# Gated cross-attention, then a top-two mixture of experts with shared expert

A Trainium2 kernel in raw Bass, and a series of changes to it. Each change is traced through the code, then its result is given.

The kernel takes tokens in groups of two 128-row blocks and runs a software pipeline of STEPS steps over them: normalisation, keys and queries split into bf16 pieces, scores, softmax, values, residual, second normalisation, routing and dispatch. TensorE multiplies into PSUM, ScalarE and Vector evacuate and transform, GpSimd takes powers, third pieces and indirect DMAs, and SP moves most of the remaining data. The dispatched rows then go through the experts tile by tile in a loop of TURN tiles per trip, while a shared expert is computed in chunks of four blocks, and both results are added into x_all before it is stored. Every engine has its own instruction stream, and named semaphores with counts of the form g + 1 order the writers and readers of each buffer. Small buffers are reused per group or by g % 2, so a writer of a later group must be ordered behind the readers of an earlier one.

## The inputs

The reference program's inputs, by name, type and shape:

~~~text
x: float32 [16, 128, 256]
ctx_768: float32 [16, 128, 192]
mask_BxS_bk0: bool [16, 128]
g_xattn: float32 [1]
g_ffn: float32 [1]
L0_xattn_Wq: float32 [256, 256]
L0_xattn_Wkv: float32 [512, 192]
L0_ffn_w_router: float32 [256, 8]
L0_ffn_fc1_w: float32 [8, 256, 512]
L0_ffn_fc2_w: float32 [8, 256, 256]
L0_ffn_gate_w: float32 [256, 512]
L0_ffn_up_w: float32 [256, 512]
L0_ffn_down_w: float32 [512, 256]
~~~

## The kernel

This version passes the check below. Parts that the changes do not touch are left out, as marked.

~~~python
from contextlib import ExitStack
import numpy as np
import concourse.bass as bass
from concourse import mybir
ALU = mybir.AluOpType
ACT = mybir.ActivationFunctionType
F32 = mybir.dt.float32
F32R = mybir.dt.float32r
BF16 = mybir.dt.bfloat16
I32 = mybir.dt.int32
U32 = mybir.dt.uint32
U8 = mybir.dt.uint8
AX_X = mybir.AxisListType.X
P = 128
HEADS = 16
HD = 16
PIECES = 6
VW = 32
NV = 96
K_ROWS = [(0, 0), (0, 1), (0, 2), (1, 3), (1, 4), (2, 5)]
Q_ROWS = [(0, 0), (0, 3), (0, 5), (1, 1), (1, 4), (2, 2)]
TURN = 8
CLAMPED = "the tables are clamped to this range on the chip"
HEAD = 5
EPS = 1e-5
TWO_ONES = float(np.array([0x3F803F80], np.uint32).view(np.float32)[0])
class Tile:
    def __init__(self, i, c):
        self.i, self.c = i, c
    def n(self, plus=0):
        return self.c + plus if isinstance(self.i, int) else self.i * TURN + (self.c + plus)
    def laps(self, d, more=0):
        const = 16 * ((self.c + d) // 4 + more)
        return const if isinstance(self.i, int) else self.i * (4 * TURN) + const
    def since(self, first):
        return not isinstance(self.i, int) or self.c >= first
def build_program(nc, x, ctx_t, mask, gates, wq, wk, wv, w_router, fc1, fc2, gate_w, up_w, down_w, out):
    T, D = x.shape
    B = T // P
    G = B // 2
    TG = 2 * P
    KC = ctx_t.shape[0]
    E = w_router.shape[2]
    FI = fc1.shape[2] // 2
    ISH = gate_w.shape[2]
    R = T + P
    NULL_ROW = E * R
    NT = (2 * T + E * (P - 1)) // P
    ROW = D + 2
    CH = 4
    NCH = B // CH
    NJ = ISH // P
    xs = nc.dram_tensor("dispatched", (NULL_ROW + P, ROW), F32, kind="Internal").ap()
    ys = nc.dram_tensor("expert_rows", (2 * T, D), F32, kind="Internal").ap()
# ... lines 55 to 57 left out
    with ExitStack() as es:
        start = {}
        def sb(name, shape, dt=F32):
            start[name] = (nc.sbuf_base + 31) // 32 * 32
            return es.enter_context(nc.sbuf_tensor(name, shape, dt))
        def over(name, place, shape, words=0):
            return nc.alloc_sbuf_tensor_at(name, shape, F32R, offset=start[place] + 4 * words)
        def sem(name):
            return es.enter_context(nc.semaphore(name))
# ... lines 67 to 163 left out
        fc2_hi, fc2_lo = over("fc2_hi", "row_s", [P, 2 * E, D]), over("fc2_lo", "fc2_s", [P, 2 * E, D])
        assert start["row_s"] + 4 * 2 * E * D <= start["att_1"] + 4 * D
        gate_hi, gate_lo = over("gate_hi", "work", [P, 2, ISH]), over("gate_lo", "gate_s", [P, 2, ISH])
        up_hi, up_lo = over("up_hi", "work", [P, 2, ISH], 2 * ISH), over("up_lo", "up_s", [P, 2, ISH])
# ... lines 168 to 188 left out
        ps = es.enter_context(nc.psum_tensor("ps", [P, 8, 512], F32))
        ps_s = ps[:, 0:2, :].rearrange("p b (h t) -> p (b h) t", h=4)
        ps_t = ps[:, 2:4, :].rearrange("p b (h t) -> p (b h) t", h=4)
        ps_o = ps[:, 4, :]
        ps_kq = ps[:, 5, :]
        ps_v = ps[:, 6, :]
        ps_c = ps[:, 7, :]
        ps_x = ps_c.rearrange("p (k t) -> p k t", k=2)
        ps_m = ps_c[0:3 * HEADS, 256:256 + P // 2].bitcast(BF16)
        sums_0 = [ps[:, 5 + t // 2, D * (t % 2):D * (t % 2) + D] for t in range(CH)]
        sums = [ps[:, 4 + t, 0:D] for t in range(CH)]
        names = """x_in0 x_in1 x_rest ctx_in0 ctx_in1 wq_in wk_in wv_in kones_ok small_in wr_in ffn_in fc1_in fc2_in
            const_ok tanh_ok gates_done zero_row_ok v_ones_ok wr_ok
            ln1_var rs1_ok nm_ok xn_ok xnt_done xnt_ok k_done q_done v_done v_ok
            k1_ok k2_ok k3_ok q1_ok q2_ok q3_ok kr_ok qr_ok qst0 qst1 kst0 kst1
            s_done00 s_done01 s_done10 s_done11 max_ok00 max_ok01 max_ok10 max_ok11 pieces_ok0 pieces_ok1
            maxt_done0 maxt_done1 maxt_ok0 maxt_ok1 rows_in0 rows_in1
            st_done00 st_done01 st_done10 st_done11 probs_ok00 probs_ok01 probs_ok10 probs_ok11
            pv_done00 pv_done01 pv_done10 pv_done11 ot_ok0 ot_ok1 ot_done0 ot_done1 o_read0 o_read1
            ln2_var0 ln2_var1 rs2_ok0 rs2_ok1 xn2_ok0 xn2_ok1 dup_ok0 dup_ok1
            x2t_done xt_ok router_done lg_read dif_ok ex_ok oh_ok w_ok pos_done pos_read slots_ok cum_ok
            scat0 scat1 table_ok pad_out dve_link pool_link
            gu0_done hid0_ok gu_done sil_ok hid_ok down_done base_ok
            tile_in0 tile_in1 tile_in2 tile_in3 xst_done xst_ok h_done silm_ok act_ok actt_done actt_ok y_done y_ok
            dst_ok ysc0 ysc1 ysc2 ysc3 y_in0 y_in1 y_added sig_ok out_done
            fhi_ok flo_ok high_ok low_ok xlo_ok prod_ok hhi_ok f2hi_ok f2lo_ok ahi_ok""".split()
        S = {n: sem(n) for n in names}
        def four(name):
            return [[S[f"{name}{j}{h}"] for h in range(2)] for j in range(2)]
        def two(name):
            return [S[f"{name}{j}"] for j in range(2)]
        x_in0, x_in1, x_rest = S["x_in0"], S["x_in1"], S["x_rest"]
        wq_in, wk_in, wv_in, kones_ok = S["wq_in"], S["wk_in"], S["wv_in"], S["kones_ok"]
        small_in, wr_in, ffn_in, fc1_in, fc2_in = S["small_in"], S["wr_in"], S["ffn_in"], S["fc1_in"], S["fc2_in"]
        const_ok, tanh_ok, gates_done, zero_row_ok = S["const_ok"], S["tanh_ok"], S["gates_done"], S["zero_row_ok"]
        v_ones_ok, wr_ok, ln1_var, rs1_ok = S["v_ones_ok"], S["wr_ok"], S["ln1_var"], S["rs1_ok"]
        xn_ok, xnt_done, xnt_ok = S["xn_ok"], S["xnt_done"], S["xnt_ok"]
        k_done, q_done, v_done, v_ok = S["k_done"], S["q_done"], S["v_done"], S["v_ok"]
        k_ok, q_ok = [S["k1_ok"], S["k2_ok"], S["k3_ok"]], [S["q1_ok"], S["q2_ok"], S["q3_ok"]]
        kr_ok, qr_ok, nm_ok = S["kr_ok"], S["qr_ok"], S["nm_ok"]
        gu0_done, hid0_ok = S["gu0_done"], S["hid0_ok"]
        ctx_in, qst, kst, rows_in, scat = two("ctx_in"), two("qst"), two("kst"), two("rows_in"), two("scat")
        s_done, max_ok, st_done, probs_ok, pv_done = (four("s_done"), four("max_ok"), four("st_done"),
                                                      four("probs_ok"), four("pv_done"))
        pieces_ok, maxt_done, maxt_ok = two("pieces_ok"), two("maxt_done"), two("maxt_ok")
        ot_ok, ot_done, o_read, ln2_var = two("ot_ok"), two("ot_done"), two("o_read"), two("ln2_var")
        rs2_ok, xn2_ok, dup_ok = two("rs2_ok"), two("xn2_ok"), two("dup_ok")
        x2t_done, xt_ok, router_done, lg_read = S["x2t_done"], S["xt_ok"], S["router_done"], S["lg_read"]
        dif_ok, ex_ok, oh_ok, w_ok = S["dif_ok"], S["ex_ok"], S["oh_ok"], S["w_ok"]
        pos_done, pos_read, slots_ok, cum_ok = S["pos_done"], S["pos_read"], S["slots_ok"], S["cum_ok"]
        table_ok, pad_out = S["table_ok"], S["pad_out"]
        dve_link, pool_link = S["dve_link"], S["pool_link"]
        gu_done, sil_ok, hid_ok, down_done, base_ok = (S["gu_done"], S["sil_ok"], S["hid_ok"], S["down_done"],
                                                       S["base_ok"])
        tile_in = [S[f"tile_in{r}"] for r in range(4)]
        ysc = [S[f"ysc{r}"] for r in range(4)]
        y_got = [S["y_in0"], S["y_in1"]]
        xst_done, xst_ok, h_done, silm_ok, act_ok = (S["xst_done"], S["xst_ok"], S["h_done"], S["silm_ok"],
                                                     S["act_ok"])
        actt_done, actt_ok, y_done, y_ok, dst_ok = (S["actt_done"], S["actt_ok"], S["y_done"], S["y_ok"],
                                                    S["dst_ok"])
        fhi_ok, flo_ok, high_ok, low_ok = S["fhi_ok"], S["flo_ok"], S["high_ok"], S["low_ok"]
# ... lines 251 to 253 left out
        def held(eng, value):
            return value if isinstance(value, int) else eng.to_reg(value)
        STEPS = G + 6
        BANKS_0 = [(5, 6), (0, 1)]
        BANKS_1 = [(2, 3), (0, 1)]
        def live(g):
            return 0 <= g < G
        def expert_steps(eng, body, load=None):
            def run(i, c, n):
                values = load(i, c, n) if load else None
                for r in range(n):
                    body(Tile(i, c + r), *([values[r]] if load else []))
            turns = (NT - HEAD) // TURN
            run(0, 0, HEAD)
            with eng.Fori(0, turns) as i:
                run(i, HEAD, TURN)
            run(0, HEAD + TURN * turns, NT - HEAD - TURN * turns)
        block = es.enter_context(nc.Block())
        @block.sync
        def _(sp):
            sp.dma_start(x_all[:, 0:2, :], x_view[:, 0:2, :]).then_inc(x_in0, 16)
            def load_ctx(g):
                if g >= 2:
                    sp.wait_ge(k_done, g - 1)
                    sp.wait_ge(v_done, g - 1)
                sp.dma_start(ctx_s[:, g % 2], ctx_t[:, :, TG * g:TG * g + TG]).then_inc(ctx_in[g % 2], 16)
            def stack_free(g):
                if g >= 2:
                    for j in range(2):
                        for h in range(2):
                            sp.wait_ge(st_done[j][h], g - 1)
            def stack_k(g, piece):
                sp.wait_ge(k_ok[piece], g + 1)
                for p, row in K_ROWS:
                    if p == piece:
                        sp.dma_start(k_st[row:PIECES * HD:PIECES, g % 2].rearrange("p h t -> p (h t)"),
                                     k_pc[:, p, :]).then_inc(kst[g % 2], 16)
            def stack_q(g, piece):
                sp.wait_ge(q_ok[piece], g + 1)
                for p, row in Q_ROWS:
                    if p == piece:
                        sp.dma_start(q_st[row:PIECES * HD:PIECES, g % 2].rearrange("p h t -> p (h t)"),
                                     q_pc[:, p, :]).then_inc(qst[g % 2], 16)
            def max_rows(g, j):
                sp.wait_ge(maxt_ok[j], g + 1)
                if g >= 2:
                    sp.wait_ge(st_done[j][0], g - 1)
                    sp.wait_ge(st_done[j][1], g - 1)
                sp.dma_start(q_st[PIECES * HD:PIECES * HD + 3, g % 2, :, P * j:P * j + P],
                             mx_t[:, j, :]).then_inc(rows_in[j], 16)
            for s in range(STEPS):
# ... lines 305 to 314 left out
                if s == 0:
                    sp.dma_start(mask_u[:, :], mask).then_inc(small_in, 16)
                    sp.dma_start(gate_r[:, :], gates).then_inc(small_in, 16)
                    sp.dma_start(wv_s[:, :, :], wv).then_inc(wv_in, 16)
                    sp.dma_start(x_all[:, 2:4, :], x_view[:, 2:4, :]).then_inc(x_in1, 16)
                    sp.wait_ge(wr_ok, 1)
                    sp.dma_start(wr_s[:, :, 0:E], w_router).then_inc(wr_in, 16)
                    sp.dma_start(x_all[:, 4:B, :], x_view[:, 4:B, :]).then_inc(x_rest, 16)
                if live(s - 1):
                    stack_free(s - 1)
# ... lines 325 to 339 left out
            def first_rows(i, c, n):
                at = base_i[0:1, c:c + n] if isinstance(i, int) else base_i[0:1, bass.ds(i * TURN + c, n)]
                return nc.values_load_multi_w_load_instructions(
                    at, engines=[mybir.EngineType.SP], min_val=0, max_val=NULL_ROW,
                    skip_runtime_bounds_check_because=CLAMPED)[1]
            def load_tile(t, row):
                r = t.c % 4
                if t.since(4):
                    sp.wait_ge(xst_done, t.n(-3))
                    sp.wait_ge(dst_ok, t.n(-3))
                sp.dma_start(xs_in[:, r, :], xs[bass.ds(row, P), :]).then_inc(tile_in[r], 16)
            expert_steps(sp, load_tile, lambda i, c, n: first if c == 0 else first_rows(i, c, n))
            for r in range(4):
                sp.wait_ge(ysc[r], 16 * len(range(r, NT, 4)))
            for c in range(NCH):
# ... lines 355 to 360 left out
                sp.dma_start(out_view[:, CH * (c - 2):CH * (c - 1), :],
                             x_all[:, CH * (c - 2):CH * (c - 1), :]).then_inc(out_done, 16)
            sp.wait_ge(y_added, NCH - 1)
            sp.dma_start(out_view[:, B - 2 * CH:B - CH, :], x_all[:, B - 2 * CH:B - CH, :]).then_inc(out_done, 16)
            for t in range(CH):
                sp.wait_ge(base_ok, B - CH + t + 1)
                sp.dma_start(out_view[:, B - CH + t, :], x_all[:, B - CH + t, :]).then_inc(out_done, 16)
            sp.wait_ge(out_done, 16 * (NCH - 1 + CH))
        @block.gpsimd
        def _(pool):
            nc.gpsimd.memset(wr_s[:, :, :], 0.0).then_inc(wr_ok, 1)
            nc.gpsimd.memset(ident[:, :], 0.0).then_inc(pool_link, 1)
            nc.gpsimd.memset(ident_b[:, :], 0.0).then_inc(pool_link, 1)
            nc.gpsimd.memset(before[:, :], 1.0).then_inc(pool_link, 1)
            nc.gpsimd.memset(tri_f[:, :, :], 1.0).then_inc(pool_link, 1)
            nc.gpsimd.memset(mhalf[:, :], -0.5).then_inc(pool_link, 1)
            pool.wait_ge(pool_link, 5)
            nc.gpsimd.affine_select(out=ident[:, :], in_=ident[:, :], compare_op=ALU.not_equal, fill=1.0,
                                    base=0, pattern=[[-1, P]], channel_multiplier=1).then_inc(const_ok, 1)
            nc.gpsimd.affine_select(out=ident_b[:, :], in_=ident_b[:, :], compare_op=ALU.not_equal, fill=1.0,
                                    base=0, pattern=[[-1, P]], channel_multiplier=1).then_inc(const_ok, 1)
            nc.gpsimd.affine_select(out=before[:, :], in_=before[:, :], compare_op=ALU.is_gt, fill=0.0,
                                    base=0, pattern=[[1, P]], channel_multiplier=-1).then_inc(const_ok, 1)
            nc.gpsimd.affine_select(out=tri_f[:, :, :], in_=tri_f[:, :, :], compare_op=ALU.is_ge, fill=0.0,
                                    base=0, pattern=[[1, 8], [-1, 8]], channel_multiplier=0).then_inc(const_ok, 1)
            nc.gpsimd.iota(e_i[:, :], pattern=[[1, 8]], base=0, channel_multiplier=0).then_inc(const_ok, 1)
            nc.gpsimd.iota(t_i[:, :], pattern=[[1, NT]], base=0, channel_multiplier=0).then_inc(const_ok, 1)
            nc.gpsimd.iota(dest_i[:, :], pattern=[[-2, 2], [-1, 2]], base=2 * T,
                           channel_multiplier=-2 * B).then_inc(const_ok, 1)
            nc.gpsimd.memset(zrow[:, :], 0.0).then_inc(zero_row_ok, 1)
            pool.wait_ge(zero_row_ok, 1)
            nc.gpsimd.dma_start(xs[NULL_ROW:NULL_ROW + P, :], zrow[:, :]).then_inc(scat[1], 16)
            def power1(b0, b1, count):
                pool.wait_ge(ln1_var, count)
                nc.gpsimd.tensor_tensor(rs1[:, b0:b1], ve1[:, b0:b1], mhalf[:, b0:b1], ALU.pow).then_inc(rs1_ok, 1)
            def power2(g, j):
                pool.wait_ge(ln2_var[j], g + 1)
                nc.gpsimd.tensor_tensor(rs2[:, g % 2, j:j + 1], ve2[:, g % 2, j:j + 1], mhalf[:, 0:1],
                                        ALU.pow).then_inc(rs2_ok[j], 1)
            def dispatch(g):
                pool.wait_ge(slots_ok, g + 1)
                pool.wait_ge(w_ok, g + 1)
                pool.wait_ge(dup_ok[0], g + 1)
                pool.wait_ge(dup_ok[1], g + 1)
                for m in range(4):
                    nc.gpsimd.indirect_dma_start(
                        xs, bass.IndirectOffsetOnAxis(slot_u[:, g % 2, m:m + 1], 0), row_s[:, g % 2, m, :], None,
                        bounds_check=NULL_ROW + P - 1, oob_is_err=False).then_inc(scat[g % 2], 16)
            def third(g, taken, rest, second, out, ready):
                pool.wait_ge(second, g + 1)
                if g:
                    pool.wait_ge(taken[(g - 1) % 2], 96 * ((g - 1) // 2 + 1))
                nc.gpsimd.tensor_tensor(out[:, 2, :], rest, out[:, 1, :], ALU.subtract).then_inc(ready, 1)
            power1(0, 2, 1)
            power1(2, 4, 2)
            for s in range(STEPS):
                if live(s - 3):
                    power2(s - 3, 0)
                if live(s - 5):
                    dispatch(s - 5)
                if live(s - 3):
                    power2(s - 3, 1)
                if live(s):
                    third(s, kst, k_rest, k_ok[1], k_pc, k_ok[2])
                if s == 0:
                    power1(4, B, 3)
                if live(s):
                    third(s, qst, q_rest, q_ok[1], q_pc, q_ok[2])
            def low_half(low, w, high):
                nc.gpsimd.tensor_tensor(low, w, high.bitcast(F32), ALU.subtract).then_inc(low_ok, 1)
            def scatter(t):
                r = t.c % 4
                tiles = held(pool, t.n(1))
                pool.wait_ge(pool_link, 5)
                pool.wait_ge(y_ok, tiles)
                pool.wait_ge(dst_ok, tiles)
                nc.gpsimd.indirect_dma_start(
                    ys, bass.IndirectOffsetOnAxis(dst_u[:, r:r + 1], 0), y_out[:, r, :], None,
                    bounds_check=2 * T - 1, oob_is_err=False).then_inc(ysc[r], 16)
                if isinstance(t.i, int) and t.c in (1, 3):
                    c = 2 + t.c // 2
                    tokens = slice(CH * P * c, CH * P * (c + 1))
                    pool.wait_ge(high_ok, c + 2)
                    low_half(xt_lo[:, :, tokens], xt_all[:, :, tokens], xt_hi[:, 2 * c - 4:2 * c - 2, :])
            for n, (low, w, high) in enumerate(((gate_lo, gate_s, gate_hi), (up_lo, up_s, up_hi),
                                                (down_lo, down_s, down_hi))):
                pool.wait_ge(gu_done, NJ)
                pool.wait_ge(flo_ok, E)
                if n == 2:
                    pool.wait_ge(down_done, 2 * CH)
                pool.wait_ge(high_ok, n + 1)
                low_half(low[:, :, :], w[:, :, :], high[:, :, :])
            expert_steps(pool, scatter)
        @block.scalar
        def _(sa):
            sa.dma_start(wk_s[:, :, :, :], wk).then_inc(wk_in, 16)
            sa.dma_start(wq_s[:, :, :, :], wq).then_inc(wq_in, 16)
            def load_experts(e):
                sa.dma_start(fc1_s[:, 2 * e:2 * e + 2, :], fc1[:, 2 * e:2 * e + 2, :]).then_inc(fc1_in, 16)
                sa.dma_start(fc2_s[:, 2 * e:2 * e + 2, :], fc2[:, 2 * e:2 * e + 2, :]).then_inc(fc2_in, 16)
            def norm1(g):
                sa.wait_ge(nm_ok, min(g + 1, 3))
                if g:
                    sa.wait_ge(xnt_done, g)
                for j in range(2):
                    b = 2 * g + j
                    nc.scalar.activation(xn[:, j, :], x_all[:, b, :], ACT.Identity, bias=nm1[:, b:b + 1],
                                         scale=rm1[:, b:b + 1]).then_inc(xn_ok, 1)
            def first(g, done, taken, out, ready):
                sa.wait_ge(done, g + 1)
                if g:
                    sa.wait_ge(taken[(g - 1) % 2], 96 * ((g - 1) // 2 + 1))
                nc.scalar.activation(out[:, 0, :], ps_kq, ACT.Copy).then_inc(ready, 1)
            def second(g, rest_ok, rest, out, ready):
                sa.wait_ge(rest_ok, g + 1)
                nc.scalar.activation(out[:, 1, :], rest, ACT.Copy).then_inc(ready, 1)
            def normed_t(g):
                sa.wait_ge(xnt_done, g + 1)
                if g:
                    sa.wait_ge(q_done, g)
                nc.scalar.activation(xn_t[:, :, :], ps_v.rearrange("p (k t) -> p k t", k=2),
                                     ACT.Copy).then_inc(xnt_ok, 1)
            def values_in(g):
                sa.wait_ge(v_done, g + 1)
                if g == 0:
                    sa.wait_ge(v_ones_ok, 1)
                    sa.wait_ge(tanh_ok, 1)
                if g >= 2:
                    sa.wait_ge(pv_done[0][1], g - 1)
                    sa.wait_ge(pv_done[1][1], g - 1)
                dst = v_s[:, g % 2].rearrange("p j (h e) -> p j h e", e=VW)[:, :, :, 0:HD]
                nc.scalar.activation(dst, ps_v.rearrange("p (j h e) -> p j h e", j=2, h=HEADS), ACT.Copy,
                                     scale=tg[:, 0:1]).then_inc(v_ok, 1)
            def max_t(g, j):
                sa.wait_ge(maxt_done[j], g + 1)
                if g:
                    sa.wait_ge(rows_in[j], 16 * g)
                nc.scalar.activation(mx_t[:, j, :], ps_m, ACT.Copy).then_inc(maxt_ok[j], 1)
            def exp(g, j, h):
                sa.wait_ge(st_done[j][h], g + 1)
                if g:
                    sa.wait_ge(pv_done[j][h], g)
                nc.scalar.activation(probs[:, 2 * j + h], ps_t, ACT.Exp, scale=HD ** -0.5
                                     ).then_inc(probs_ok[j][h], 1)
            def heads_out(g, j):
                sa.wait_ge(pv_done[j][1], g + 1)
                if j:
                    sa.wait_ge(ot_done[0], g + 1)
                elif g:
                    sa.wait_ge(ot_done[1], g)
                nc.scalar.activation(ot_s[:, :], ps_o, ACT.Copy).then_inc(ot_ok[j], 1)
            def second_row(g, j):
                sa.wait_ge(xn2_ok[j], g + 1)
                nc.scalar.activation(row_s[:, g % 2, 2 * j + 1, 0:D], row_s[:, g % 2, 2 * j, 0:D],
                                     ACT.Copy).then_inc(dup_ok[j], 1)
            def tokens_t(g):
                sa.wait_ge(x2t_done, g + 1)
                nc.scalar.activation(xt_all[:, :, TG * g:TG * g + TG], ps_x, ACT.Copy).then_inc(xt_ok, 1)
            def second_score(g):
                sa.wait_ge(dif_ok, g + 1)
                nc.scalar.activation(ex[:, :, :], dif[:, :, :], ACT.Exp).then_inc(ex_ok, 1)
            def high_of_fc1(e):
                sa.wait_ge(fc1_in, 16 * E)
                nc.scalar.activation(fc1_hi[:, 2 * e:2 * e + 2, :], fc1_s[:, 2 * e:2 * e + 2, :],
                                     ACT.Copy).then_inc(fhi_ok, 1)
            def gate_tanh(j):
                sa.wait_ge(gu0_done, j + 1)
                if j >= 2:
                    sa.wait_ge(hid0_ok, j - 1)
                nc.scalar.activation(sig_0[:, j % 2], ps[:, BANKS_0[j % 2][0], :], ACT.Tanh, scale=0.5
                                     ).then_inc(sig_ok, 1)
# ... lines 532 to 587 left out
            def gate_silu(c, j, bank):
                sa.wait_ge(gu_done, (c - 1) * NJ + j + 1)
                if c == 1 and j < 2:
                    sa.wait_ge(hid0_ok, NJ)
                else:
                    sa.wait_ge(hid_ok, (c - 1) * NJ + j - 1)
                nc.scalar.activation(sil_sh[:, j % 2], ps[:, bank, :], ACT.Silu).then_inc(sil_ok, 1)
            def high_half(out, w):
                nc.scalar.activation(out, w, ACT.Copy).then_inc(high_ok, 1)
            gate_silu(1, 0, BANKS_1[0][0])
            gate_silu(1, 1, BANKS_1[1][0])
# ... lines 599 to 602 left out
            for e in range(E):
                nc.scalar.activation(fc2_hi[:, 2 * e:2 * e + 2, :], fc2_s[:, 2 * e:2 * e + 2, :],
                                     ACT.Copy).then_inc(f2hi_ok, 1)
            high_half(gate_hi[:, :, :], gate_s[:, :, :])
            gate_silu(1, 2, BANKS_1[0][0])
# ... lines 608 to 610 left out
            def rows_in_halves(t, d):
                par = (t.c + d) % 2
                sa.wait_ge(xst_done, t.n(d + 1))
                if t.since(2 - d):
                    sa.wait_ge(h_done, t.n(d - 1))
                nc.scalar.activation(xs_hi[:, par],
                                     ps[:, par, 0:2 * P].rearrange("p (k t) -> p k t", k=2),
                                     ACT.Copy).then_inc(xst_ok, 1)
            def expert_silu(t, d):
                par = (t.c + d) % 2
                sa.wait_ge(h_done, t.n(d + 1))
                if t.since(2 - d):
                    sa.wait_ge(act_ok, t.n(d - 1))
                nc.scalar.activation(sil[:, par], ps[:, 2 + par, 0:FI], ACT.Silu).then_inc(silm_ok, 1)
            def expert_y(t, d):
                r = (t.c + d) % 4
                sa.wait_ge(y_done, t.n(d + 1))
                if t.since(4 - d):
                    sa.wait_ge(ysc[r], t.laps(d))
                nc.scalar.activation(y_out[:, r, :], ps[:, 5 + r % 2, 0:D], ACT.Copy,
                                     scale=wt[:, r:r + 1]).then_inc(y_ok, 1)
# ... lines 632 to 647 left out
            for c in range(2, NCH):
                for j in range(NJ):
# ... lines 650 to 652 left out
                    if j == 0:
                        sa.wait_ge(down_done, c * CH)
                    nc.scalar.activation(hid_hi[:, j, :], sil_sh[:, j % 2], ACT.Copy).then_inc(hhi_ok, 1)
        @block.vector
        def _(ve):
            links = [0]
            def link(ins):
                links[0] += 1
                ins.then_inc(dve_link, 1)
                ve.wait_ge(dve_link, links[0])
            def relink():
                if links[0]:
                    ve.wait_ge(dve_link, links[0])
                    ve.sem_clear(dve_link)
                    links[0] = 0
# ... lines 668 to 670 left out
            def stats(b0, b1):
                for b in range(b0, b1):
                    nc.vector.bn_stats(st1[:, b, :], x_all[:, b, :]).then_inc(dve_link, 1)
                links[0] += b1 - b0
                ve.wait_ge(dve_link, links[0])
# ... lines 676 to 678 left out
                ve.wait_ge(dve_link, links[0])
                nc.vector.tensor_scalar(ve1[:, b0:b1], mv1[:, b0:b1, 1], EPS, None, ALU.add).then_inc(ln1_var, 1)
            def first_norm(b0, b1, count):
                ve.wait_ge(rs1_ok, count)
                link(nc.vector.tensor_tensor(rm1[:, b0:b1], rs1[:, b0:b1], mask_f[:, b0:b1], ALU.mult))
                nc.vector.scalar_tensor_tensor(nm1[:, b0:b1], mv1[:, b0:b1, 0], -1.0, rm1[:, b0:b1],
                                               ALU.mult, ALU.mult).then_inc(nm_ok, 1)
            def gated(j):
                ve.wait_ge(sig_ok, j + 1)
                link(nc.vector.scalar_tensor_tensor(sig_0[:, j % 2], sig_0[:, j % 2], 1.0,
                                                    ps[:, BANKS_0[j % 2][0], :], ALU.add, ALU.mult))
                nc.vector.scalar_tensor_tensor(hid_0[:, j, :], sig_0[:, j % 2], 0.5, ps[:, BANKS_0[j % 2][1], :],
                                               ALU.mult, ALU.mult).then_inc(hid0_ok, 1)
            def rest(g, whole, high, low, last, out, ready):
                ve.wait_ge(high, g + 1)
                if g:
                    ve.wait_ge(last, g)
                nc.vector.tensor_tensor(out, whole, low[:, 0, :], ALU.subtract).then_inc(ready, 1)
            def maxima(g, j, h):
                ve.wait_ge(s_done[j][h], g + 1)
                if g:
                    ve.wait_ge(pieces_ok[j], g)
                nc.vector.reduce_max(mx[:, j, 8 * h:8 * h + 8], ps_s, AX_X).then_inc(max_ok[j][h], 1)
            def pieces(g, j):
                ve.wait_ge(max_ok[j][0], g + 1)
                ve.wait_ge(max_ok[j][1], g + 1)
                if g:
                    ve.wait_ge(maxt_done[j], g)
                link(nc.vector.tensor_scalar(mx_pc[:, j, 0, :], mx[:, j, :], -1.0, None, ALU.mult))
                link(nc.vector.scalar_tensor_tensor(mx_rest[:, :], mx[:, j, :], -1.0, mx_pc[:, j, 0, :],
                                                    ALU.mult, ALU.subtract))
                link(nc.vector.tensor_copy(mx_pc[:, j, 1, :], mx_rest[:, :]))
                nc.vector.tensor_tensor(mx_pc[:, j, 2, :], mx_rest[:, :], mx_pc[:, j, 1, :],
                                        ALU.subtract).then_inc(pieces_ok[j], 1)
            atts = [att[:, :], att_1[:, :]]
            def attended(g, j):
                ve.wait_ge(ot_done[j], g + 1)
                o = ps_o.rearrange("p (h e) -> p h e", e=VW)
                link(nc.vector.reciprocal(rsum[:, :], o[:, :, HD]))
                nc.vector.tensor_tensor(atts[j].rearrange("p (h e) -> p h e", e=HD), o[:, :, 0:HD],
                                        rsum[:, :].unsqueeze(2).broadcast_to([P, HEADS, HD]),
                                        ALU.mult).then_inc(o_read[j], 1)
            def residual(g, j):
                ve.wait_ge(o_read[j], g + 1)
                xb = x_all[:, 2 * g + j, :]
                link(nc.vector.tensor_tensor(xb, xb, atts[j], ALU.add))
                link(nc.vector.bn_stats(st2[:, :], xb))
                link(nc.vector.bn_aggr(mv2[:, g % 2, j, :], st2[:, :]))
                nc.vector.tensor_scalar(ve2[:, g % 2, j:j + 1], mv2[:, g % 2, j, 1:2], EPS, None, ALU.add
                                        ).then_inc(ln2_var[j], 1)
            def norm2(g, j):
                ve.wait_ge(rs2_ok[j], g + 1)
                if g >= 1:
                    ve.wait_ge(scat[g % 2], 64 * (g // 2) + 16 * (g % 2))
                nc.vector.tensor_scalar(row_s[:, g % 2, 2 * j, 0:D], x_all[:, 2 * g + j, :], mv2[:, g % 2, j, 0:1],
                                        rs2[:, g % 2, j:j + 1], ALU.subtract, ALU.mult).then_inc(xn2_ok[j], 1)
            def logits(g):
                ve.wait_ge(router_done, g + 1)
                nc.vector.tensor_copy(lg[:, :, :], ps_c[:, 0:2 * NV].rearrange("p (j e) -> p j e", j=2)[:, :, 0:8]
                                      ).then_inc(lg_read, 1)
            def choice(g):
                ve.wait_ge(lg_read, g + 1)
# ... lines 741 to 751 left out
                ve.wait_ge(cum_ok, g + 1)
                link(nc.vector.tensor_tensor(cnt[:, :, :], oh[:, :, 0, :], oh[:, :, 1, :], ALU.add))
                nc.vector.tensor_tensor(cum[:, 1, :], cum[:, 0, :], cnt[:, 0, :], ALU.add).then_inc(oh_ok, 1)
            def places(g):
                ve.wait_ge(pos_done, g + 1)
                nc.vector.tensor_tensor(slot[:, :, :], ps_c[:, 192:208].rearrange("p (j e) -> p j e", j=2),
                                        er_f[:, :].unsqueeze(1).broadcast_to([P, 2, 8]), ALU.add
                                        ).then_inc(pos_read, 1)
                ve.wait_ge(pos_read, g + 1)
# ... lines 761 to 765 left out
                nc.vector.tensor_copy(slot_u[:, g % 2, :], slot_f[:, :]).then_inc(slots_ok, 1)
                nc.vector.tensor_tensor(cum[:, 0, :], cum[:, 1, :], cnt[:, 1, :], ALU.add).then_inc(cum_ok, 1)
            def weights(g):
                ve.wait_ge(ex_ok, g + 1)
                link(nc.vector.tensor_scalar(den[:, :, :], ex[:, :, :], 1.0, None, ALU.add))
                link(nc.vector.reciprocal(sc1[:, :, :], den[:, :, :]))
                if g >= 1:
# ... lines 773 to 778 left out
                link(nc.vector.tensor_copy(row_s[:, g % 2, :, D], dest_f[:, :]))
                nc.vector.tensor_scalar(dest_f[:, :], dest_f[:, :], -4.0, None, ALU.add).then_inc(w_ok, 1)
                ve.wait_ge(w_ok, g + 1)
            link(nc.vector.memset(v_s[:, :, :, :], 0.0))
# ... lines 783 to 848 left out
            def sum_and_add(c, at, banks):
                for t in range(CH):
                    ve.wait_ge(down_done, c * CH + t + 1 if c >= 1 else (t | 1) + 1)
                    xb = x_all[:, at + t, :] if isinstance(at, int) else x_all[:, bass.ds(at + t, 1), :].rearrange(
                        "p a d -> p (a d)")
                    nc.vector.scalar_tensor_tensor(xb, banks[t], tg[:, 1:2], xb, ALU.mult, ALU.add
                                                   ).then_inc(base_ok, 1)
            def times(c, j):
                ve.wait_ge(sil_ok, j + 1)
                nc.vector.tensor_tensor(hid_1[:, j, :], ps[:, BANKS_1[j % 2][1], :], sil_sh[:, j % 2], ALU.mult
                                        ).then_inc(hid_ok, 1)
            times(1, 0)
            ve.wait_ge(pos_done, G)
            link(nc.vector.tensor_copy(c_f[:, :], ps_c[0:1, 224:232]))
            nc.vector.tensor_tensor(pad_f[:, :], er_f[0:1, :], c_f[:, :], ALU.add).then_inc(dve_link, 1)
            links[0] += 1
            link(nc.vector.tensor_scalar(c_up[:, :], c_f[:, :], float(P - 1), None, ALU.add))
# ... lines 866 to 885 left out
            def low_of_fc1(e):
                ve.wait_ge(fhi_ok, e + 1)
                nc.vector.tensor_tensor(fc1_lo[:, 2 * e:2 * e + 2, :], fc1_s[:, 2 * e:2 * e + 2, :],
                                        fc1_hi[:, 2 * e:2 * e + 2, :].bitcast(F32), ALU.subtract).then_inc(flo_ok, 1)
            def low_of_fc2(e):
                ve.wait_ge(f2hi_ok, e + 1)
                nc.vector.tensor_tensor(fc2_lo[:, 2 * e:2 * e + 2, :], fc2_s[:, 2 * e:2 * e + 2, :],
                                        fc2_hi[:, 2 * e:2 * e + 2, :].bitcast(F32), ALU.subtract).then_inc(f2lo_ok, 1)
# ... lines 894 to 906 left out
            def expert_rows(t, d):
                par = (t.c + d) % 2
                ve.wait_ge(xst_ok, t.n(d + 1))
                if t.since(2 - d):
                    ve.wait_ge(h_done, t.n(d - 1))
                nc.vector.tensor_tensor(xs_lo[:, par],
                                        ps[:, par, 0:2 * P].rearrange("p (k t) -> p k t", k=2),
                                        xs_hi[:, par].bitcast(F32), ALU.subtract).then_inc(xlo_ok, 1)
            def expert_dst(t, d):
                r = (t.c + d) % 4
                ve.wait_ge(tile_in[r], t.laps(d, 1))
                if t.since(4 - d):
                    ve.wait_ge(ysc[r], t.laps(d))
                nc.vector.tensor_copy(wt[:, r:r + 1], xs_in[:, r, D + 1:D + 2])
                nc.vector.tensor_scalar(dst_u[:, r:r + 1], xs_in[:, r, D:D + 1], -1.0, float(2 * T),
                                        ALU.mult, ALU.add).then_inc(dst_ok, 1)
            def expert_act(t, d):
                par = (t.c + d) % 2
                ve.wait_ge(silm_ok, t.n(d + 1))
                if t.since(2 - d):
                    ve.wait_ge(actt_done, t.n(d - 1))
                nc.vector.tensor_tensor(act[:, par], ps[:, 2 + par, FI:2 * FI], sil[:, par], ALU.mult
                                        ).then_inc(act_ok, 1)
            def expert_actt(t):
# ... lines 931 to 934 left out
                whole = ps[:, 4, 0:2 * P].rearrange("p (k t) -> p k t", k=2)
                nc.vector.tensor_copy(act_hi[:, par], whole).then_inc(ahi_ok, 1)
                ve.wait_ge(ahi_ok, t.n(1))
                nc.vector.tensor_tensor(act_lo[:, par], whole, act_hi[:, par].bitcast(F32),
                                        ALU.subtract).then_inc(actt_ok, 1)
            def step(t):
                if t.c + 2 < NT:
                    expert_rows(t, 2)
                if t.c + 1 < NT:
                    expert_act(t, 1)
                    expert_dst(t, 1)
                expert_actt(t)
# ... lines 947 to 952 left out
            def product(c, j):
                ve.wait_ge(sil_ok, (c - 1) * NJ + j + 1)
                nc.vector.tensor_tensor(sil_sh[:, j % 2], ps[:, 2 + (j + 1) % 2, :], sil_sh[:, j % 2], ALU.mult
                                        ).then_inc(prod_ok, 1)
            def low_of_hidden(c, j):
                ve.wait_ge(hhi_ok, (c - 2) * NJ + j + 1)
                nc.vector.tensor_tensor(hid_lo[:, j, :], sil_sh[:, j % 2], hid_hi[:, j, :].bitcast(F32),
                                        ALU.subtract).then_inc(hid_ok, 1)
            def add_experts(c):
                ve.wait_ge(y_got[c % 2], 16 * (c // 2 + 1))
                ve.wait_ge(base_ok, min(CH * (c + 1), CH * (NCH - 1)))
                xc = x_all[:, CH * c:CH * c + CH, :]
                link(nc.vector.tensor_tensor(xc, xc, y_in[c % 2][:, :, 0], ALU.add))
                nc.vector.tensor_tensor(xc, xc, y_in[c % 2][:, :, 1], ALU.add).then_inc(y_added, 1)
            for j in range(NJ):
                product(2, j)
# ... lines 969 to 985 left out
        def _(pe):
# ... lines 987 to 1082 left out
            def values(g, j, h):
                pe.wait_ge(probs_ok[j][h], g + 1)
                if h == 0:
                    if j:
                        pe.wait_ge(o_read[0], g + 1)
                    else:
                        pe.wait_ge(v_ok, g + 1)
                        if g:
                            pe.wait_ge(o_read[1], g)
                for n in range(8):
                    head = 8 * h + n
# ... lines 1094 to 1098 left out
            def values_t(g, j):
                pe.wait_ge(ot_ok[j], g + 1)
                for blk in range(4):
                    last = nc.tensor.matmul(ps_o[:, P * blk:P * blk + P], ot_s[:, P * blk:P * blk + P], ident[:, :],
                                            is_transpose=True, start=True, stop=True)
                last.then_inc(ot_done[j], 1)
            def tokens_t(g):
                pe.wait_ge(xn2_ok[0], g + 1)
                pe.wait_ge(xn2_ok[1], g + 1)
                pe.wait_ge(maxt_ok[1], min(g + 2, G))
                if g:
# ... lines 1110 to 1153 left out
            def down_0():
                pe.wait_ge(hid0_ok, NJ)
                for t in range(CH):
                    for i in range(NJ):
                        last = nc.tensor.matmul(sums_0[t], hid_0[:, i, P * t:P * t + P], down_s[:, i, :],
                                                start=i == 0, stop=i == NJ - 1)
                    last.then_inc(down_done, 1)
# ... lines 1161 to 1240 left out
            for i in range(NJ):
# ... lines 1242 to 1245 left out
                for t in range(CH):
                    last = nc.tensor.matmul(sums[t], hid_1[:, i, P * t:P * t + P], down_s[:, i, :],
                                            start=i == 0, stop=i == NJ - 1)
                    if i == NJ - 1:
                        last.then_inc(down_done, 1)
            def products(out, high, low, x_high, x_low, first, last):
                for n, (a, b) in enumerate(((high, x_high), (high, x_low), (low, x_high))):
                    ins = nc.tensor.matmul(out, a, b, start=first and n == 0, stop=last and n == 2)
                return ins
# ... lines 1255 to 1338 left out
def kernel(x, ctx_768, mask_BxS_bk0, g_xattn, g_ffn, L0_xattn_Wq, L0_xattn_Wkv, L0_ffn_w_router,
# ... lines 1340 to 1343 left out
    def tiles(w, p):
        w = np.asarray(w)
        w = w.reshape(*w.shape[:-2], w.shape[-2] // p, p, w.shape[-1])
        return np.moveaxis(w, -2, 0)
# ... lines 1348 to 1371 left out
    args = [nc.dram_tensor(n, a.shape, mybir.dt.from_np(a.dtype), kind="ExternalInput").ap()
            for n, a in arrays.items()]
    out = nc.dram_tensor("out", (batch * seq, d), F32, kind="ExternalOutput").ap()
# ... lines 1375 to 1378 left out
~~~

## The check

Each version is built for the chip and then run in the instruction-level simulator with its race detector on. The run must end, and the outputs must be finite and agree with the reference within bounds. A version can fail by a data race (a PSUM bank conflict among them), a semaphore race, a deadlock, NaN or inf, wrong values, a read of memory that it has not written, or a refusal by the build. The simulator fills memory that was never written with NaN and refuses most reads of bytes that still belong to an earlier tile.

## Change 1, to the kernel above

This one passes the check and is taken as given; later changes start from it.

~~~diff
--- before.py
+++ after.py
@@ -205,7 +205,7 @@
             maxt_done0 maxt_done1 maxt_ok0 maxt_ok1 rows_in0 rows_in1
             st_done00 st_done01 st_done10 st_done11 probs_ok00 probs_ok01 probs_ok10 probs_ok11
             pv_done00 pv_done01 pv_done10 pv_done11 ot_ok0 ot_ok1 ot_done0 ot_done1 o_read0 o_read1
-            ln2_var0 ln2_var1 rs2_ok0 rs2_ok1 xn2_ok0 xn2_ok1 dup_ok0 dup_ok1
+            ln2_var0 ln2_var1 x2_ok0 x2_ok1 rs2_ok0 rs2_ok1 xn2_ok0 xn2_ok1 dup_ok0 dup_ok1
             x2t_done xt_ok router_done lg_read dif_ok ex_ok oh_ok w_ok pos_done pos_read slots_ok cum_ok
             scat0 scat1 table_ok pad_out dve_link pool_link
             gu0_done hid0_ok gu_done sil_ok hid_ok down_done base_ok
@@ -232,7 +232,7 @@
                                                       four("probs_ok"), four("pv_done"))
         pieces_ok, maxt_done, maxt_ok = two("pieces_ok"), two("maxt_done"), two("maxt_ok")
         ot_ok, ot_done, o_read, ln2_var = two("ot_ok"), two("ot_done"), two("o_read"), two("ln2_var")
-        rs2_ok, xn2_ok, dup_ok = two("rs2_ok"), two("xn2_ok"), two("dup_ok")
+        rs2_ok, xn2_ok, dup_ok, x2_ok = two("rs2_ok"), two("xn2_ok"), two("dup_ok"), two("x2_ok")
         x2t_done, xt_ok, router_done, lg_read = S["x2t_done"], S["xt_ok"], S["router_done"], S["lg_read"]
         dif_ok, ex_ok, oh_ok, w_ok = S["dif_ok"], S["ex_ok"], S["oh_ok"], S["w_ok"]
         pos_done, pos_read, slots_ok, cum_ok = S["pos_done"], S["pos_read"], S["slots_ok"], S["cum_ok"]
@@ -268,6 +268,7 @@
             with eng.Fori(0, turns) as i:
                 run(i, HEAD, TURN)
             run(0, HEAD + TURN * turns, NT - HEAD - TURN * turns)
+        atts = [att[:, :], att_1[:, :]]
         block = es.enter_context(nc.Block())
         @block.sync
         def _(sp):
@@ -397,6 +398,10 @@
                 pool.wait_ge(ln2_var[j], g + 1)
                 nc.gpsimd.tensor_tensor(rs2[:, g % 2, j:j + 1], ve2[:, g % 2, j:j + 1], mhalf[:, 0:1],
                                         ALU.pow).then_inc(rs2_ok[j], 1)
+            def add_attended(g, j):
+                pool.wait_ge(o_read[j], g + 1)
+                xb = x_all[:, 2 * g + j, :]
+                nc.gpsimd.tensor_tensor(xb, xb, atts[j], ALU.add).then_inc(x2_ok[j], 1)
             def dispatch(g):
                 pool.wait_ge(slots_ok, g + 1)
                 pool.wait_ge(w_ok, g + 1)
@@ -414,16 +419,18 @@
             power1(0, 2, 1)
             power1(2, 4, 2)
             for s in range(STEPS):
-                if live(s - 3):
-                    power2(s - 3, 0)
                 if live(s - 5):
                     dispatch(s - 5)
                 if live(s - 3):
+                    add_attended(s - 3, 1)
                     power2(s - 3, 1)
                 if live(s):
                     third(s, kst, k_rest, k_ok[1], k_pc, k_ok[2])
                 if s == 0:
                     power1(4, B, 3)
+                if live(s - 2):
+                    add_attended(s - 2, 0)
+                    power2(s - 2, 0)
                 if live(s):
                     third(s, qst, q_rest, q_ok[1], q_pc, q_ok[2])
             def low_half(low, w, high):
@@ -719,10 +726,8 @@
                                         rsum[:, :].unsqueeze(2).broadcast_to([P, HEADS, HD]),
                                         ALU.mult).then_inc(o_read[j], 1)
             def residual(g, j):
-                ve.wait_ge(o_read[j], g + 1)
-                xb = x_all[:, 2 * g + j, :]
-                link(nc.vector.tensor_tensor(xb, xb, atts[j], ALU.add))
-                link(nc.vector.bn_stats(st2[:, :], xb))
+                ve.wait_ge(x2_ok[j], g + 1)
+                link(nc.vector.bn_stats(st2[:, :], x_all[:, 2 * g + j, :]))
                 link(nc.vector.bn_aggr(mv2[:, g % 2, j, :], st2[:, :]))
                 nc.vector.tensor_scalar(ve2[:, g % 2, j:j + 1], mv2[:, g % 2, j, 1:2], EPS, None, ALU.add
                                         ).then_inc(ln2_var[j], 1)
~~~

## Change 2, on top of change 1

~~~diff
--- before.py
+++ after.py
@@ -419,6 +419,9 @@
             power1(0, 2, 1)
             power1(2, 4, 2)
             for s in range(STEPS):
+                if live(s - 3):
+                    add_attended(s - 3, 0)
+                    power2(s - 3, 0)
                 if live(s - 5):
                     dispatch(s - 5)
                 if live(s - 3):
@@ -717,9 +720,10 @@
                 link(nc.vector.tensor_copy(mx_pc[:, j, 1, :], mx_rest[:, :]))
                 nc.vector.tensor_tensor(mx_pc[:, j, 2, :], mx_rest[:, :], mx_pc[:, j, 1, :],
                                         ALU.subtract).then_inc(pieces_ok[j], 1)
-            atts = [att[:, :], att_1[:, :]]
             def attended(g, j):
                 ve.wait_ge(ot_done[j], g + 1)
+                if g:
+                    ve.wait_ge(x2_ok[j], g)
                 o = ps_o.rearrange("p (h e) -> p h e", e=VW)
                 link(nc.vector.reciprocal(rsum[:, :], o[:, :, HD]))
                 nc.vector.tensor_tensor(atts[j].rearrange("p (h e) -> p h e", e=HD), o[:, :, 0:HD],
~~~

The change adds calls of add_attended and power2 for (s - 3, 0) at the start of each GpSimd step, makes attended wait on x2_ok, and drops Vector's own atts. Two things are to be checked: whether each x_all block 2 * g receives atts[0] exactly once, and whether the count of x2_ok[j] that attended(g, j) awaits means that add_attended(g - 1, j) has finished.

GpSimd's step s now starts with `add_attended(s - 3, 0)` and still holds `add_attended(s - 2, 0)` further down. Group g is added in step g + 2 and again in step g + 3, so block 2 * g receives atts[0] twice. x2_ok[0] gains two per group: counts 1 and 2 both come from group 0, so `attended(2, 0)`, which awaits 2, learns nothing of `add_attended(1, 0)`. For j = 1 one call per group remains.

power2 is doubled too. Both calls of power2(g, 0) write `rs2[:, g % 2, j:j + 1]` and wait only for ln2_var[0] to reach g + 1, a count met before the first write began. That write signals rs2_ok[0], which nothing in GpSimd's stream awaits. Between the two calls stand third's waits for group g + 2, but the printed kernel issued power2(g, 0) after them and did not deadlock, so they cannot depend on its signal. The second write of rs2 is unordered against the first, a data race.

In group 0 the second addition follows the first through x2_ok[0], residual and ln2_var[0]; its wrong sum shows only when outputs are compared. By the Trainium skill's "GPSIMD Engine Reference" each core finishes its share before the next instruction, so on a chip the two writes of rs2 would run in order on each core, while the sum would still be wrong.

Verdict: it fails with a data race.

Result: the version failed with a data race.

~~~text
RaceCondition: Single-core race (core 0)
WRITE(rs2) without proper synchronization with prior op WRITE(rs2) which is Pool instruction #30, but this WRITE is only synchronized with Pool instructions through #29.
Prior Instruction I-669 :  PL TensorTensor wait:S[ln2_var0]>=1 out=[dt.float32@rs2_set:[[4, 128], [1, 1]]] in=[dt.float32@ve2_set:[[4, 128], [1, 1]], dt.float32@mhalf_set:[[16, 128], [1, 1]]] op=AluOpType.pow  update:S[rs2_ok0]++1
Current Instruction I-676 :  PL TensorTensor wait:S[ln2_var0]>=1 out=[dt.float32@rs2_set:[[4, 128], [1, 1]]] in=[dt.float32@ve2_set:[[4, 128], [1, 1]], dt.float32@mhalf_set:[[16, 128], [1, 1]]] op=AluOpType.pow  update:S[rs2_ok0]++1
~~~

## Change 3, on top of change 1

~~~diff
--- before.py
+++ after.py
@@ -726,8 +726,10 @@
                                         rsum[:, :].unsqueeze(2).broadcast_to([P, HEADS, HD]),
                                         ALU.mult).then_inc(o_read[j], 1)
             def residual(g, j):
-                ve.wait_ge(x2_ok[j], g + 1)
-                link(nc.vector.bn_stats(st2[:, :], x_all[:, 2 * g + j, :]))
+                ve.wait_ge(o_read[j], g + 1)
+                xb = x_all[:, 2 * g + j, :]
+                link(nc.vector.tensor_tensor(xb, xb, atts[j], ALU.add))
+                link(nc.vector.bn_stats(st2[:, :], xb))
                 link(nc.vector.bn_aggr(mv2[:, g % 2, j, :], st2[:, :]))
                 nc.vector.tensor_scalar(ve2[:, g % 2, j:j + 1], mv2[:, g % 2, j, 1:2], EPS, None, ALU.add
                                         ).then_inc(ln2_var[j], 1)
~~~

The change makes residual on Vector wait on o_read and add atts[j] into x_all before bn_stats, with add_attended on GpSimd left as it is. Two things are to be checked: whether each x_all block receives atts[j] exactly once, and whether a semaphore orders every Vector access to that block against GpSimd's access to it.

`nc.gpsimd.tensor_tensor(xb, xb, atts[j], ALU.add)` in add_attended still updates x_all[:, 2 * g + j, :] once for every group and both j. residual(g, j) now issues `nc.vector.tensor_tensor(xb, xb, atts[j], ALU.add)` on the same block. Two additions are therefore made where one is wanted.

Both engines start on one signal: each waits for o_read[j] to reach g + 1, which attended(g, j) raises. add_attended ends by raising x2_ok[j], but the diff deletes `ve.wait_ge(x2_ok[j], g + 1)`, the only wait on that semaphore in the version it starts from. GpSimd's next instruction, power2(g, j), waits for ln2_var[j], which residual(g, j) raises after its own add, so no later GpSimd signal can reach Vector in time either.

Vector's add therefore reads the x_all block with nothing ordering it after GpSimd's write, a data race already at group 0. On a chip either engine could read before the other has written. The doubled addition is a second fault, but values are compared only after the run.

Verdict: it fails with a data race.

Result: the version failed with a data race.

~~~text
RaceCondition: Single-core race (core 0)
READ(x_all) without proper synchronization with prior op WRITE(x_all) which is Pool instruction #29, but this READ is only synchronized with Pool instructions through #27.
Prior Instruction I-667 :  PL TensorTensor wait:S[o_read0]>=1 out=[dt.float32@x_all_set:[[4096, 128], [1, 256]]] in=[dt.float32@x_all_set:[[4096, 128], [1, 256]], dt.float32@att_set:[[256, 128], [1, 256]]] op=AluOpType.add  update:S[x2_ok0]++1
Current Instruction I-1859 : DVE TensorTensor wait:S[o_read0]>=1 out=[dt.float32@x_all_set:[[4096, 128], [1, 256]]] in=[dt.float32@x_all_set:[[4096, 128], [1, 256]], dt.float32@att_set:[[256, 128], [1, 256]]] op=AluOpType.add  update:S[dve_link]++1
~~~

## Change 4, on top of change 1

~~~diff
--- before.py
+++ after.py
@@ -717,9 +717,10 @@
                 link(nc.vector.tensor_copy(mx_pc[:, j, 1, :], mx_rest[:, :]))
                 nc.vector.tensor_tensor(mx_pc[:, j, 2, :], mx_rest[:, :], mx_pc[:, j, 1, :],
                                         ALU.subtract).then_inc(pieces_ok[j], 1)
-            atts = [att[:, :], att_1[:, :]]
             def attended(g, j):
                 ve.wait_ge(ot_done[j], g + 1)
+                if g:
+                    ve.wait_ge(x2_ok[j], g)
                 o = ps_o.rearrange("p (h e) -> p h e", e=VW)
                 link(nc.vector.reciprocal(rsum[:, :], o[:, :, HD]))
                 nc.vector.tensor_tensor(atts[j].rearrange("p (h e) -> p h e", e=HD), o[:, :, 0:HD],
~~~

The change makes attended(g, j) wait until x2_ok[j] reaches g when g is nonzero, and removes Vector's own definition of atts. Two things are to be checked: whether that count means that add_attended(g - 1, j) has finished reading atts[j], and whether GpSimd can reach add_attended(g - 1, j) without waiting for Vector work placed after attended(g, j).

GpSimd calls `add_attended(s - 2, 0)` and `add_attended(s - 3, 1)` once per step under live, so each j has one call per group, in order, and each adds 1 to x2_ok[j]. add_attended(g, j) itself waits for o_read[j] to reach g + 1, which attended(g, j) has yet to raise. Only the calls for groups 0 to g - 1 can have counted, so x2_ok[j] at g means that all of them have completed, add_attended(g - 1, j) included. Group 0 has no earlier reader and skips the wait.

In the version it starts from, residual(g - 1, j) on Vector already waits for x2_ok[j] to reach g. The printed kernel's residual read atts[j] itself, and its values are right, so residual(g - 1, j) stands before attended(g, j), which overwrites that buffer. No diff moves a Vector call. Vector has thus passed the same count before it meets the new wait, and no new dependence arises.

With the local line gone, atts is the list defined before the block, with the same two views.

Verdict: it passes the check.

Result: the version passed the check.
